# A change to a kernel

A Trainium2 kernel in Tile for eight cores. Each change is traced through the code before it is run; then its result is given, and at the end why.

## The inputs

From the reference program:

~~~python
kernel_name = 'mk_flamingo_gated_d2_seqx_r2_9564f7'
~~~

The reference program's inputs, by name, type and shape, before any split over the cores:

~~~text
x: bfloat16 [2, 1024, 512]
ctx_512: bfloat16 [2, 2048, 256]
g_xattn: bfloat16 [2]
g_ffn: bfloat16 [2]
L0_xattn_Wk: bfloat16 [512, 512]
L0_xattn_bk: bfloat16 [512]
L0_xattn_Wq: bfloat16 [512, 512]
L0_xattn_bq: bfloat16 [512]
L0_xattn_Wv: bfloat16 [512, 512]
L0_xattn_bv: bfloat16 [512]
L0_xattn_Wck: bfloat16 [256, 512]
L0_xattn_bck: bfloat16 [512]
L0_xattn_Wcq: bfloat16 [512, 512]
L0_xattn_bcq: bfloat16 [512]
L0_xattn_Wcv: bfloat16 [256, 512]
L0_xattn_bcv: bfloat16 [512]
L0_xattn_Wp: bfloat16 [512, 512]
L0_xattn_bp: bfloat16 [512]
L0_ffn_Ws: bfloat16 [512, 8]
L0_ffn_bs: bfloat16 [8]
L0_ffn_W1: bfloat16 [8, 512, 2048]
L0_ffn_b1: bfloat16 [8, 2048]
L0_ffn_W2: bfloat16 [8, 2048, 512]
L0_ffn_b2: bfloat16 [8, 512]
L1_xattn_Wq: bfloat16 [512, 512]
L1_xattn_bq: bfloat16 [512]
L1_xattn_Wk: bfloat16 [256, 512]
L1_xattn_bk: bfloat16 [512]
L1_xattn_Wv: bfloat16 [256, 512]
L1_xattn_bv: bfloat16 [512]
L1_xattn_Wo: bfloat16 [512, 512]
L1_xattn_bo: bfloat16 [512]
L1_ffn_Wr: bfloat16 [512, 8]
L1_ffn_W1: bfloat16 [8, 512, 2048]
L1_ffn_b1: bfloat16 [8, 2048]
L1_ffn_W2: bfloat16 [8, 2048, 512]
L1_ffn_b2: bfloat16 [8, 512]
~~~

## The kernel

This version passes the check below.

~~~python
import concourse.bass as bass
from concourse import mybir
from concourse.kernels.custom_comms.mesh import tile_mesh_allgather_device, tile_mesh_alltoall_device
BF = mybir.dt.bfloat16
F32 = mybir.dt.float32
I32 = mybir.dt.int32
ACTF = mybir.ActivationFunctionType
OP = mybir.AluOpType
AX = mybir.AxisListType
RG = [list(range(8))]
ALL = ("core_a", "core_b", "hbm")
HG = ("core_b", "hbm")
SCALE = 1.0 / (32.0 ** 0.5)
EPS = 1e-5
PE, ACT = mybir.EngineType.PE, mybir.EngineType.Activation
NSUB = 32
NROUND = 5
BOUND = 1e18
def input_shard_spec():
    spec = {"x": ("core_a", None, None), "ctx_512": ("core_a", None, None)}
    for n in ("Wk", "Wq", "Wv", "Wck", "Wcq", "Wcv"):
        spec["L0_xattn_" + n] = (None, HG)
    for n in ("bk", "bq", "bv", "bck", "bcq", "bcv"):
        spec["L0_xattn_" + n] = (HG,)
    for l in ("L0", "L1"):
        spec[l + "_ffn_W1"] = (ALL, None, None)
        spec[l + "_ffn_W2"] = (ALL, None, None)
        spec[l + "_ffn_b1"] = (ALL, None)
        spec[l + "_ffn_b2"] = (ALL, None)
    return spec
class K:
    pass
def kernel(tc, ins, outs):
    nc = tc.nc
    s = K()
    s.tc, s.nc, s.ins = tc, nc, ins
    order = tc.manual_schedule(engines={PE, ACT})
    with tc.sbuf_pool(name="perm", bufs=1) as perm, tc.psum_pool(name="ps", bufs=1) as ps, order:
        s.perm, s.ps, s.out = perm, ps, outs[0]
        s.res = perm.tile([128, 2, 512], F32, name="res")
        with tc.sbuf_pool(name="kv1", bufs=1) as kv1:
            s.kv1 = kv1
            s.k1T = kv1.tile([128, 4, 2048], BF, name="k1T")
            s.v1 = kv1.tile([128, 16, 512], BF, name="v1")
            s.spare = []
            with tc.sbuf_pool(name="a0", bufs=1) as a0:
                attn0(s, a0)
            with tc.sbuf_pool(name="m0", bufs=1) as m0:
                moe(s, m0, 0, 256, ACTF.Gelu_apprx_tanh)
            with tc.sbuf_pool(name="a1", bufs=1) as a1:
                attn1(s, a1)
        with tc.sbuf_pool(name="m1", bufs=1) as m1:
            moe(s, m1, 1, 512, ACTF.Gelu)
def bank(s, n):
    if n % 4 < 2:
        return psum(s, "S", [128, 2, 512], bufs=2)[:, 0, :]
    return psum(s, "YD"[n % 4 - 2], [128, 512])[:]
def idle_work(s, n, eng=None):
    for _ in range(min(n, len(s.spare))):
        s.spare.pop(0)(eng or s.nc.scalar)
def keep_warm(s, n):
    if n:
        t = psum(s, "Y", [128, 512])
    for _ in range(n):
        s.nc.tensor.matmul(t[:], lhsT=s.ones[:, 0:128], rhs=s.ones[:], start=True, stop=True)
def columns(s, t, lhsT, rhs, start, stop):
    for r in range(0, 128, 32):
        s.nc.tensor.matmul(t[r : r + 32], lhsT=lhsT[:, r : r + 32], rhs=rhs, start=start, stop=stop, tile_position=(0, r), skip_group_check=True)
def psum(s, tag, shape, dt=F32, bufs=1):
    return s.ps.tile(shape, dt, name=tag, tag=tag, bufs=bufs)
def band(s, name, dt, fill, op, keep, dims=(128,), step=1):
    nc = s.nc
    t = s.perm.tile([128, *dims], dt, name=name)
    nc.gpsimd.memset(t[:], keep)
    pat = [[step, dims[0]]] + [[0, d] for d in dims[1:]]
    nc.gpsimd.affine_select(out=t[:], in_=t[:], compare_op=op, fill=fill, base=0, pattern=pat, channel_multiplier=-1)
    return t
URGENT = ("L0_xattn_bq", "L0_xattn_bk", "L0_xattn_bcq", "L0_xattn_bck", "L0_xattn_bv", "L0_xattn_bcv")
LATER = ("L0_xattn_bp", "L1_xattn_bo", "L1_xattn_bq", "L1_xattn_bk", "L1_xattn_bv", "L0_ffn_b1", "L1_ffn_b1")
def bias_rows(s, names, eng, nm):
    rows = s.perm.tile([56, 128], BF, name="brows" + nm)
    at = {}
    r = 0
    for n in names:
        a = s.ins[n]
        a = a[0] if "b1" in n else a[:]
        c = a.shape[0] // 128
        eng.dma_start(out=rows[r : r + c, :], in_=a.rearrange("(n p) -> n p", p=128))
        at[n] = r
        r += c
    return rows, r, at
def bias_cols(s, rows, r, at, nm):
    pb = psum(s, "m", [128, 64], BF, bufs=2)
    s.nc.tensor.transpose(pb[:, 0:r], rows[0:r, :], s.ident[0:r, 0:r])
    t = s.perm.tile([128, 56], F32, name="bT" + nm)
    s.nc.vector.tensor_copy(t[:, 0:r], pb[:, 0:r])
    for n in at:
        s.bcol[n] = (t, at[n])
def consts(s):
    nc, perm = s.nc, s.perm
    s.bcol = {}
    s.ones = perm.tile([128, 512], BF, name="ones")
    nc.vector.memset(s.ones[:], 1.0)
    s.zero = perm.tile([1, 512], BF, name="zero")
    nc.vector.memset(s.zero[:], 0.0)
    s.ones_f = perm.tile([128, 128], F32, name="ones_f")
    nc.vector.memset(s.ones_f[:], 1.0)
    s.nhalf = perm.tile([128, 8], F32, name="nhalf")
    nc.vector.memset(s.nhalf[:], -0.5)
    s.dstep = perm.tile([128, NSUB - 1], F32, name="dstep")
    nc.vector.memset(s.dstep[:], -32.0)
    for lo, hi, d in ((1, 3, 2.0**-9), (3, 4, 2.0**-8), (5, 6, 2.0**-7), (9, 10, 2.0**-6), (17, 18, 2.0**-5)):
        nc.vector.memset(s.dstep[:, lo - 1 : hi - 1], -32.0 * (1.0 - d))
    s.ident = band(s, "ident", BF, 0.0, OP.is_equal, 1.0)
    s.causal = band(s, "causal", BF, 0.0, OP.is_ge, 3.0e38)
def small_loads(s):
    nc, perm, ins = s.nc, s.perm, s.ins
    s.late = bias_rows(s, LATER, nc.sync, "1")
    g = perm.tile([1, 4], BF, name="gates")
    nc.sync.dma_start(out=g[0:1, 0:2], in_=ins["g_xattn"][:].unsqueeze(0))
    nc.sync.dma_start(out=g[0:1, 2:4], in_=ins["g_ffn"][:].unsqueeze(0))
    s.g = g
    s.row = {}
    for n in ("L0_xattn_bp", "L1_xattn_bo", "L0_ffn_b2", "L1_ffn_b2", "L0_ffn_bs"):
        a = ins[n]
        d = a.shape[-1]
        t = perm.tile([1, d], BF, name="row_" + n)
        nc.sync.dma_start(out=t[:], in_=a[:] if len(a.shape) == 2 else a[:].unsqueeze(0))
        s.row[n] = t
def consts_late(s):
    nc, perm, ins = s.nc, s.perm, s.ins
    s.causalT = band(s, "causalT", BF, 3.0e38, OP.is_gt, -3.0e38)
    s.upper = band(s, "upper", BF, 0.0, OP.is_gt, 1.0)
    s.pick = band(s, "pick", BF, 0.0, OP.is_equal, 1.0, (16, 128))
    s.iota = perm.tile([128, 512], BF, name="iota")
    nc.gpsimd.iota(s.iota[:], pattern=[[1, 512]], base=-256, channel_multiplier=0, allow_small_or_imprecise_dtypes=True)
    s.kidx = perm.tile([128, 4], F32, name="kidx")
    nc.gpsimd.iota(s.kidx[:], pattern=[[128, 4]], base=-256, channel_multiplier=1, allow_small_or_imprecise_dtypes=True)
    s.cidx = perm.tile([128, NSUB - 1, 16], BF, name="cidx")
    nc.gpsimd.iota(s.cidx[:], pattern=[[1, NSUB - 1], [0, 16]], base=1, channel_multiplier=0, allow_small_or_imprecise_dtypes=True)
def gates_row(s):
    s.gt = s.perm.tile([1, 4], F32, name="gt")
    s.nc.scalar.activation(s.gt[:], s.g[:], ACTF.Tanh)
def gates(s):
    nc, perm = s.nc, s.perm
    pg = psum(s, "m", [128, 4], F32, bufs=2)
    nc.tensor.matmul(pg[:], lhsT=s.ones_f[0:1, :], rhs=s.gt[:], start=True, stop=True)
    s.gate = perm.tile([128, 4], F32, name="gate")
    nc.vector.tensor_copy(s.gate[:], pg[:])
def bias(s, n, i=0):
    t, c = s.bcol[n]
    return t[:, c + i : c + i + 1]
def load_w(s, pool, n, kc, m, eng=None, tag=None):
    t = pool.tile([128, kc, m], BF, name="w_" + n, tag=tag or "w_" + n)
    a = s.ins[n]
    a = a[0] if len(a.shape) == 3 else a[:]
    (eng or s.nc.sync).dma_start(out=t[:], in_=a.rearrange("(c p) m -> p c m", p=128))
    return t
def ln_coef(s, pool, x, n, nm):
    nc = s.nc
    st = pool.tile([128, n, 6], F32, name="st" + nm)
    mv = pool.tile([128, n, 2], F32, name="mv" + nm)
    ve = pool.tile([128, n], F32, name="ve" + nm)
    rs = pool.tile([128, n], F32, name="rs" + nm)
    for i in range(n):
        nc.vector.bn_stats(st[:, i, :], x[:, i, :])
    for i in range(n):
        nc.vector.bn_aggr(mv[:, i, :], st[:, i, :])
    nc.vector.tensor_scalar_add(ve[:], mv[:, :, 1], EPS)
    nc.gpsimd.tensor_tensor(rs[:], ve[:], s.nhalf[:, 0:n], OP.pow)
    return mv, rs
def ln_stat(s, pool, i, nm):
    if i == 0:
        s.st = pool.tile([128, 2, 6], F32, name="st" + nm)
        s.mv = pool.tile([128, 2, 2], F32, name="mv" + nm)
        s.ve = pool.tile([128, 2], F32, name="ve" + nm)
        s.rs = pool.tile([128, 2], F32, name="rs" + nm)
    s.nc.vector.bn_stats(s.st[:, i, :], s.res[:, i, :])
    s.nc.vector.bn_aggr(s.mv[:, i, :], s.st[:, i, :])
    s.nc.vector.tensor_scalar_add(s.ve[:, i : i + 1], s.mv[:, i, 1:2], EPS)
    s.nc.gpsimd.tensor_tensor(s.rs[:, i : i + 1], s.ve[:, i : i + 1], s.nhalf[:, 0:1], OP.pow)
def router_weights(s, l, pool):
    nc = s.nc
    w, bn, ws = ((s.wp, "L0_xattn_bp", s.ws[0]), (s.wo1, "L1_xattn_bo", s.ws[1]))[l]
    wT = s.kv1.tile([128, 4, 512], BF, name=f"wT{l}", tag="wT")
    hl = s.perm.tile([128, 2, 4, 8], BF, name=f"hl{l}")
    k = s.perm.tile([128, 24], F32, name=f"rk{l}")
    s.router[l] = (hl, k)
    bb = pool.tile([128, 4, 128], BF, name=f"bb{l}")
    def turn(jp):
        t = psum(s, "m", [128, 2, 512], BF, bufs=2)
        for jj in range(2):
            for c in range(4):
                nc.tensor.transpose(t[:, jj, 128 * c : 128 * c + 128], w[:, c, 256 * jp + 128 * jj : 256 * jp + 128 * jj + 128], s.ident[:])
        (nc.scalar.copy if l else nc.vector.tensor_copy)(wT[:, 2 * jp : 2 * jp + 2, :], t[:])
        if jp == 0:
            bt, bc = s.bcol[bn]
            nc.vector.tensor_copy(bb[:], bt[:, bc : bc + 4].unsqueeze(2).broadcast_to([128, 4, 128]))
    def mult():
        t = psum(s, "m", [128, 64], bufs=2)
        for c in range(4):
            for j in range(4):
                nc.tensor.matmul(t[:, 8 * c : 8 * c + 8], lhsT=wT[:, j, 128 * c : 128 * c + 128], rhs=ws[:, j, :], start=j == 0, stop=j == 3)
        for j in range(4):
            nc.tensor.matmul(t[:, 32:40], lhsT=s.ones[:, 0:128], rhs=ws[:, j, :], start=j == 0, stop=j == 3)
        for j in range(4):
            nc.tensor.matmul(t[:, 40:48], lhsT=bb[:, j, :], rhs=ws[:, j, :], start=j == 0, stop=j == 3)
        nc.tensor.matmul(t[:, 48:56], lhsT=s.ones[0:1, 0:128], rhs=s.row["L0_ffn_bs"][:], start=True, stop=True)
        nc.vector.tensor_copy(k[:], t[:, 32:56])
        hi = hl[:, 0, :, :].rearrange("p c e -> p (c e)")
        nc.vector.tensor_copy(hi, t[:, 0:32])
        nc.vector.tensor_tensor(hl[:, 1, :, :].rearrange("p c e -> p (c e)"), t[:, 0:32], hi, OP.subtract)
    return [lambda: turn(0), lambda: turn(1), mult]
def router_old(s, l, pool, parts):
    nc = s.nc
    xT = [pool.tile([128, 4, 256], BF, name=f"roT{l}{u}") for u in range(len(parts))]
    def turn(u):
        t = psum(s, "m", [128, 4, 256], BF, bufs=2)
        for i in range(2):
            for c in range(4):
                nc.tensor.transpose(t[:, c, 128 * i : 128 * i + 128], parts[u][:, i, 128 * c : 128 * c + 128], s.ident[:])
        nc.vector.tensor_copy(xT[u][:], t[:])
    def mult():
        t = psum(s, "m", [128, 2, 8], bufs=2)
        n = 4 * len(parts)
        for i in range(2):
            for q in range(n):
                nc.tensor.matmul(t[:, i, :], lhsT=xT[q // 4][:, q % 4, 128 * i : 128 * i + 128], rhs=s.ws[l][:, q % 4, :], start=q == 0, stop=q == n - 1)
        s.old = s.perm.tile([128, 2, 8], F32, name=f"old{l}")
        k = s.router[l][1]
        nc.vector.scalar_tensor_tensor(s.old[:], k[:, 8:16].unsqueeze(1).broadcast_to([128, 2, 8]), s.gate[:, l : l + 1], t[:], OP.mult, OP.add)
    return [lambda u=u: turn(u) for u in range(len(parts))] + [mult]
def router_raw(s, l, yT):
    nc = s.nc
    hl = s.router[l][0]
    t = psum(s, "m", [128, 2, 8], bufs=2)
    for i in range(2):
        for q in range(8):
            nc.tensor.matmul(t[:, i, :], lhsT=yT[:, q % 4, 128 * i : 128 * i + 128], rhs=hl[:, q // 4, q % 4, :], start=q == 0, stop=q == 7)
    s.raw = s.perm.tile([128, 2, 8], F32, name="raw")
    nc.vector.scalar_tensor_tensor(s.raw[:], t[:], s.gate[:, l : l + 1], s.old[:], OP.mult, OP.add)
def inverse(s, pool, d, nm, chk, then=None):
    nc = s.nc
    dT = pool.tile([128, 16, 32], F32, name="dT" + nm)
    nc.vector.transpose(dT[:].rearrange("p a b -> p (a b)"), d)
    r = pool.tile([128, 16], F32, name="rT" + nm)
    nc.vector.reciprocal(r[:], dT[:, :, 0])
    jk = pool.tile([128, 16], F32, name="jk" + nm)
    nc.vector.scalar_tensor_tensor(jk[:], dT[:, :, 0], 1.0, r[:], OP.mult, OP.max, accum_out=chk)
    if then is not None:
        then()
    rb = pool.tile([128, 16, 32], F32, name="rB" + nm)
    nc.vector.tensor_copy(rb[:], r[:].unsqueeze(2).broadcast_to([128, 16, 32]))
    rc = pool.tile([128, 512], F32, name="rc" + nm)
    nc.vector.transpose(rc[:], rb[:].rearrange("p a b -> p (a b)"))
    return rc
def guard_flag(s, P, chk, n):
    nc = s.nc
    jk = P.tile([128, n], F32, name="okj")
    ok = P.tile([128, 1], F32, name="ok")
    nc.vector.tensor_scalar(jk[:], chk[:], BOUND, 0.0, OP.is_le, OP.add, accum_out=ok[:])
    t = psum(s, "m", [128, 8], bufs=2)
    nc.tensor.matmul(t[0:1, 0:1], lhsT=ok[:], rhs=s.ones_f[:, 0:1], start=True, stop=True)
    flag = P.tile([1, 1], I32, name="flag")
    nc.vector.tensor_scalar(flag[:], t[0:1, 0:1], 128.0 * n - 0.5, None, OP.is_lt)
    return flag
def guard(s, flag, body):
    idle_work(s, 2)
    keep_warm(s, 2 if s.spare else 0)
    v = s.nc.values_load(flag[0:1, 0:1])
    with s.tc.If(v > 0, preferred_fallthrough_block=False):
        with s.tc.sbuf_pool(name="ex", bufs=1) as X:
            body(X)
def exact(s, P, srcs, outs, bcol):
    nc = s.nc
    hm = P.tile([128, 4], F32, name="xhm")
    hn = P.tile([128, 4], F32, name="xhn")
    nc.vector.memset(hm[:], 0.0)
    for h in range(4):
        nc.vector.memset(hm[32 * h : 32 * h + 32, h : h + 1], 1.0)
    nc.vector.tensor_scalar(hn[:], hm[:], -1.0, 1.0, OP.mult, OP.add)
    tbl = P.tile([128, 17], BF, name="xtbl")
    nc.vector.memset(tbl[:, 0:8], 3.0e38)
    nc.vector.memset(tbl[:, 8:17], -3.0e38)
    with s.tc.For_i(0, 32) as u:
        h, blk = u % 4, u // 4
        hs = P.tile([128, 2], F32, name="xhs")
        nc.vector.tensor_copy(hs[:, 0:1], hm[:, bass.ds(h, 1)])
        nc.vector.tensor_copy(hs[:, 1:2], hn[:, bass.ds(h, 1)])
        bt = P.tile([128, 1], F32, name="xbt")
        nc.vector.tensor_copy(bt[:], bcol(blk))
        yq = P.tile([128, 128], F32, name="xyq")
        for n, (qq, kk, vv, keys, diag) in enumerate(srcs):
            qm = P.tile([128, 128], BF, name="xqm")
            nc.vector.tensor_scalar(qm[:], qq[:, bass.ds(blk * 128, 128)], hs[:, 0:1], None, OP.mult)
            kk, vv = kk(blk), vv(blk)
            if diag:
                hl = P.tile([128, 2, 8], BF, name="xhl")
                nc.vector.tensor_copy(hl[:, 0, :], tbl[:, bass.ds(7 - blk, 8)])
                nc.vector.tensor_copy(hl[:, 1, :], tbl[:, bass.ds(8 - blk, 8)])
                mask = P.tile([128, 8, 128], BF, name="xmask")
                nc.vector.tensor_tensor(mask[:], s.causalT[:].unsqueeze(1).broadcast_to([128, 8, 128]), hl[:, 0, :].unsqueeze(2).broadcast_to([128, 8, 128]), OP.min)
                nc.vector.tensor_tensor(mask[:], mask[:], hl[:, 1, :].unsqueeze(2).broadcast_to([128, 8, 128]), OP.max)
            mx = P.tile([128, 2], F32, name="xmx")
            S = []
            for c in range(keys // 1024):
                t = psum(s, "S", [128, 2, 512], bufs=2)
                for b in range(2):
                    nc.tensor.matmul(t[:, b, :], lhsT=qm[:], rhs=kk[:, 1024 * c + 512 * b : 1024 * c + 512 * b + 512], start=True, stop=True)
                t = t[:].rearrange("p a b -> p (a b)")
                if diag:
                    nc.vector.tensor_tensor(t, t, mask[:].rearrange("p a b -> p (a b)"), OP.min)
                nc.vector.tensor_reduce(mx[:, c : c + 1], t, AX.X, OP.max)
                S.append(t)
            nm = P.tile([128, 1], F32, name="xnm")
            nc.vector.tensor_reduce(nm[:], mx[:, 0 : len(S)], AX.X, OP.max)
            nc.vector.tensor_scalar(nm[:], nm[:], -SCALE, None, OP.mult)
            p = P.tile([128, 2048], BF, name="xp")
            sm = P.tile([128, 2], F32, name="xsm")
            for c, t in enumerate(S):
                nc.scalar.activation(p[:, 1024 * c : 1024 * c + 1024], t, ACTF.Exp, scale=SCALE, bias=nm[:], accum_out=sm[:, c : c + 1])
            ri = P.tile([128, 1], F32, name="xri")
            nc.vector.tensor_reduce(ri[:], sm[:, 0 : len(S)], AX.X, OP.add)
            nc.vector.reciprocal(ri[:], ri[:])
            pT = P.tile([128, 8, 128], BF, name="xpT")
            y = psum(s, "Y", [128, 512])
            nt = keys // 128
            for k0 in range(0, nt, 8):
                t = psum(s, "m", [128, 8, 128], BF, bufs=2)
                for j in range(8):
                    nc.tensor.transpose(t[:, j, :], p[:, 128 * (k0 + j) : 128 * (k0 + j) + 128], s.ident[:])
                nc.vector.tensor_copy(pT[:], t[:])
                for j in range(8):
                    nc.tensor.matmul(y[:, 0:128], lhsT=pT[:, j, :], rhs=vv[:, k0 + j, :], start=k0 + j == 0, stop=k0 + j == nt - 1)
            if n == 0:
                nc.vector.tensor_scalar(yq[:], y[:, 0:128], ri[:], None, OP.mult)
            else:
                nc.vector.scalar_tensor_tensor(yq[:], y[:, 0:128], ri[:], yq[:], OP.mult, OP.add)
        yb = P.tile([128, 128], BF, name="xyb")
        nc.vector.tensor_copy(yb[:], yq[:])
        t = psum(s, "m", [128, 128], BF, bufs=2)
        nc.tensor.transpose(t[:], yb[:], s.ident[:])
        mine = P.tile([128, 128], F32, name="xyq")
        nc.vector.tensor_scalar(mine[:], t[:], bt[:], hs[:, 0:1], OP.add, OP.mult)
        for o, base in outs:
            old = P.tile([128, 128], F32, name="xold")
            nc.vector.tensor_scalar(old[:], o[:, bass.ds(blk * 128 + base, 128)], hs[:, 1:2], None, OP.mult)
            nc.vector.tensor_tensor(o[:, bass.ds(blk * 128 + base, 128)], old[:], mine[:], OP.add)
def attn0(s, P):
    nc, tc, ins = s.nc, s.tc, s.ins
    x = P.tile([128, 8, 512], BF, name="x")
    xr = ins["x"][0].rearrange("(n p) d -> p n d", p=128)
    ctx = P.tile([128, 16, 256], BF, name="ctx", tag="ctx")
    cr = ins["ctx_512"][0].rearrange("(n p) d -> p n d", p=128)
    def lx(h):
        nc.sync.dma_start(out=x[:, 2 * h : 2 * h + 2, :], in_=xr[:, 2 * h : 2 * h + 2, :])
    def lc(h):
        nc.sync.dma_start(out=ctx[:, 8 * h : 8 * h + 8, :], in_=cr[:, 8 * h : 8 * h + 8, :])
    lx(0)
    lx(1)
    lc(0)
    wck = load_w(s, P, "L0_xattn_Wck", 2, 128)
    wcv = load_w(s, P, "L0_xattn_Wcv", 2, 128)
    wcq = load_w(s, P, "L0_xattn_Wcq", 4, 128)
    lc(1)
    urgent = bias_rows(s, URGENT, nc.scalar, "0")
    consts(s)
    warm = P.tile([128, 8], F32, name="warm")
    nc.scalar.activation(warm[:], s.nhalf[:], ACTF.Exp)
    keep_warm(s, 16)
    wk = load_w(s, P, "L0_xattn_Wk", 4, 128)
    wq = load_w(s, P, "L0_xattn_Wq", 4, 128)
    wv = load_w(s, P, "L0_xattn_Wv", 4, 128)
    lx(2)
    lx(3)
    s.wk1 = load_w(s, s.kv1, "L1_xattn_Wk", 2, 512)
    s.wv1 = load_w(s, s.kv1, "L1_xattn_Wv", 2, 512)
    s.wp = load_w(s, s.perm, "L0_xattn_Wp", 4, 512)
    s.wq1 = load_w(s, s.perm, "L1_xattn_Wq", 4, 512)
    s.wo1 = load_w(s, s.perm, "L1_xattn_Wo", 4, 512)
    s.ws = [load_w(s, s.perm, "L0_ffn_Ws", 4, 8), load_w(s, s.perm, "L1_ffn_Wr", 4, 8)]
    small_loads(s)
    load_ffn(s, 0)
    xnT = P.tile([128, 4, 1024], BF, name="xnT")
    qT = P.tile([128, 1024], BF, name="qT")
    kT = P.tile([128, 1024], BF, name="kT")
    cqT = P.tile([128, 1024], BF, name="cqT")
    v = P.tile([128, 8, 128], BF, name="v")
    ctxT = s.ctxT = s.kv1.tile([128, 2, 2048], BF, name="ctxT")
    kcT = P.tile([128, 2048], BF, name="kcT")
    vc = P.tile([128, 16, 128], BF, name="vc")
    xns = {}
    def norm(h):
        xn = xns[h] = P.tile([128, 4, 512], BF, name="xn", tag="xn")
        for u in range(2):
            n0 = 4 * h + 2 * u
            mv, rs = ln_coef(s, P, x[:, n0 : n0 + 2, :], 2, f"a{h}{u}")
            for i in range(2):
                nc.vector.tensor_scalar(xn[:, 2 * u + i, :], x[:, n0 + i, :], mv[:, i, 0:1], rs[:, i : i + 1], OP.subtract, OP.mult)
    def xT(h, cp):
        t = psum(s, "m", [128, 2, 512], BF, bufs=2)
        for i in range(4):
            for cc in range(2):
                c = 2 * cp + cc
                nc.tensor.transpose(t[:, cc, 128 * i : 128 * i + 128], xns[h][:, i, 128 * c : 128 * c + 128], s.ident[:])
        if cp and h == 0:
            nc.vector.tensor_copy(xnT[:, 2, 0:512], t[:, 0, :])
            nc.scalar.copy(xnT[:, 3, 0:512], t[:, 1, :])
        else:
            nc.vector.tensor_copy(xnT[:, 2 * cp : 2 * cp + 2, 512 * h : 512 * h + 512], t[:])
    def halves(mult, done):
        t = []
        def first():
            t.append(psum(s, "m", [128, 512], bufs=2))
            mult(t[0], 0)
        def second():
            mult(t[0], 1)
            done(t[0])
        return [first, second]
    def proj(h, w, b, dst, eng="v"):
        def mult(t, u):
            for c in (2 * u, 2 * u + 1):
                columns(s, t, w[:, c, :], xnT[:, c, 512 * h : 512 * h + 512], c == 0, c == 3)
        def done(t):
            nc.vector.tensor_scalar_add(dst[:, 512 * h : 512 * h + 512], t[:], bias(s, b))
        return halves(mult, done)
    def projv(h):
        def mult(t, u):
            for i in (2 * u, 2 * u + 1):
                for c in range(4):
                    columns(s, t[:, 128 * i : 128 * i + 128], xnT[:, c, 512 * h + 128 * i : 512 * h + 128 * i + 128], wv[:, c, :], c == 0, c == 3)
        def done(t):
            nc.vector.tensor_copy(v[:, 4 * h : 4 * h + 4, :].rearrange("p i d -> p (i d)"), t[:])
        return halves(mult, done)
    def cT(g):
        t = psum(s, "m", [128, 2, 512], BF, bufs=2)
        for c in range(2):
            for i in range(4):
                nc.tensor.transpose(t[:, c, 128 * i : 128 * i + 128], ctx[:, 4 * g + i, 128 * c : 128 * c + 128], s.ident[:])
        (nc.scalar.copy if g < 1 else nc.vector.tensor_copy)(ctxT[:, :, 512 * g : 512 * g + 512], t[:])
    def ck(g):
        t = psum(s, "m", [128, 512], bufs=2)
        for c in range(2):
            columns(s, t, wck[:, c, :], ctxT[:, c, 512 * g : 512 * g + 512], c == 0, c == 1)
        if g < 1:
            nc.scalar.activation(kcT[:, 512 * g : 512 * g + 512], t[:], ACTF.Identity, bias=bias(s, "L0_xattn_bck"))
        else:
            nc.vector.tensor_scalar_add(kcT[:, 512 * g : 512 * g + 512], t[:], bias(s, "L0_xattn_bck"))
    def cv(g):
        t = psum(s, "m", [128, 4, 128], bufs=2)
        for i in range(4):
            for c in range(2):
                columns(s, t[:, i, :], ctxT[:, c, 512 * g + 128 * i : 512 * g + 128 * i + 128], wcv[:, c, :], c == 0, c == 1)
        (nc.scalar.copy if g < 1 else nc.vector.tensor_copy)(vc[:, 4 * g : 4 * g + 4, :], t[:])
    pid = nc.vector.partition_id()
    xo = P.tile([128, 2, 512], BF, name="xo")
    s.router = {}
    Q = ("L0_xattn_bq", qT)
    KK = ("L0_xattn_bk", kT)
    CQ = ("L0_xattn_bcq", cqT)
    norm(0)
    consts_late(s)
    cT(0)
    bias_cols(s, *urgent, "0")
    ck(0)
    xT(0, 0)
    xT(0, 1)
    for f in proj(0, wcq, *CQ):
        f()
    cv(0)
    def own_tokens():
        nc.vector.tensor_copy(xo[:], x[:, bass.ds((pid % 4) * 2, 2), :])
        nc.gpsimd.tensor_copy(s.res[:], xo[:])
    w0 = router_weights(s, 0, P)
    fill = []
    def more(n, fs):
        fill.extend([("", f) for f in fs[:-1]] + [(n, fs[-1])])
    for g in (1, 2, 3):
        more(f"ck{g}", [lambda g=g: cT(g), lambda g=g: ck(g)])
        more(f"cv{g}", [lambda g=g: cv(g)])
        if g == 2:
            more("n1", [lambda: norm(1)])
    more("", [lambda: xT(1, 0), lambda: xT(1, 1)])
    more("cq1", proj(1, wcq, *CQ))
    more("k0", proj(0, wk, *KK))
    more("q0", proj(0, wq, *Q))
    more("v0", projv(0))
    more("k1", proj(1, wk, *KK))
    more("q1", proj(1, wq, *Q))
    more("v1", projv(1))
    more("", [lambda: (own_tokens(), bias_cols(s, *s.late, "1"), gates_row(s))] + w0[0:2] + [lambda: gates(s), w0[2]] + router_old(s, 0, P, [xo]))
    s.spare = kv1_pieces(s)
    for _ in range(5):
        more("", [lambda p=s.spare.pop(0): [f() for f in p("m", nc.vector)]])
    done = {"cq0"}
    done |= {"ck0", "cv0"}
    def pop():
        if fill:
            n, f = fill.pop(0)
            f()
            done.add(n)
    def need(n):
        while n not in done:
            pop()
    bvs = P.tile([128, 1], F32, name="bvs")
    nc.vector.tensor_add(bvs[:], bias(s, "L0_xattn_bv"), bias(s, "L0_xattn_bcv"))
    ydup = P.tile([128, 8, 256], BF, name="ydup", tag="xn")
    chk = P.tile([128, 4], F32, name="chk")
    ysb = P.tile([128, 2, 512], F32, name="ysb")
    steps = []
    for qc, kind in ((0, 1), (1, 1), (0, 0), (1, 0)):
        n = 16 if kind else 4 * qc + 4
        for kt in range(n):
            off = 0 if kind else max(0, kt * 128 - qc * 512)
            for hp in range(2):
                steps.append((qc, kind, kt, hp, off, kt == 0, kt == n - 1))
    pairs = len(steps) // 2
    acc = {}
    def last_sums():
        w = [(lambda eng, f=f: f()) for f in router_weights(s, 1, s.kv1)]
        kv = [(lambda eng, f=f: [g() for g in f("S", eng)]) for f in s.spare]
        s.spare = w[0:2] + kv[0:4] + w[2:3] + kv[4:]
        idle_work(s, 4)
        s.flag = guard_flag(s, P, chk, 4)
    def finish_job(qc, kind):
        y, d = acc.pop((qc, kind))
        c = 2 * qc + kind
        yc = P.tile([128, 512], F32, name="yc")
        e = nc.vector if c == 2 else nc.gpsimd
        (nc.scalar.copy if c == 2 else nc.vector.tensor_copy)(yc[:], y[:])
        rc = inverse(s, P, d[:], "0", chk[:, c : c + 1], last_sums if c == 2 else None)
        if kind:
            e.tensor_tensor(ysb[:, qc, :], yc[:], rc[:], OP.mult)
            e.tensor_tensor(ysb[:, qc, :], ysb[:, qc, :], bvs[:].broadcast_to([128, 512]), OP.add)
        else:
            e.tensor_tensor(yc[:], yc[:], rc[:], OP.mult)
            o = [ydup[:, u + 2 * qc : u + 2 * qc + 2, :].rearrange("p j t -> p (j t)") for u in (0, 4)]
            e.tensor_tensor(o[0], yc[:], ysb[:, qc, :], OP.add)
            e.tensor_copy(o[1], o[0])
    keep_warm(s, 5)
    with tc.sbuf_pool(name="pp", bufs=6) as PP:
        live = {}
        def score(i):
            qc, kind, kt, hp, off, first, last = steps[i]
            if kind == 0:
                need("k%d" % qc)
                need("q%d" % qc)
                kk, qq = kT, qT
            else:
                need("cq%d" % qc)
                need("ck%d" % (kt // 4))
                kk, qq = kcT, cqT
            S = psum(s, "S", [128, 2, 512], bufs=2)
            p = PP.tile([128, 2, 512], BF, name="p")
            for hh in range(2):
                r = 32 * (2 * hp + hh)
                nc.tensor.matmul(S[:, hh, off:512], lhsT=kk[r : r + 32, 128 * kt : 128 * kt + 128],
                                 rhs=qq[r : r + 32, 512 * qc + off : 512 * qc + 512], start=True, stop=True, tile_position=(r, 0))
            nc.scalar.activation(p[:, :, off:512], S[:, :, off:512], ACTF.Exp, scale=SCALE)
            if kind == 0 and 128 * kt >= 512 * qc:
                nc.vector.tensor_tensor(p[:, :, off : off + 128], p[:, :, off : off + 128],
                                        s.causal[:].unsqueeze(1).broadcast_to([128, 2, 128]), OP.min)
            live[i] = p
        def values(j):
            qc, kind, kt, _, off, first, last = steps[2 * j]
            if kind == 0:
                need("v%d" % qc)
                vv = v
            else:
                need("cv%d" % (kt // 4))
                vv = vc
            if (qc, kind) not in acc:
                acc[qc, kind] = (psum(s, "Y", [128, 512]), psum(s, "D", [128, 512]))
            y, d = acc[qc, kind]
            ph = [live[2 * j], live[2 * j + 1]]
            for h in range(4):
                r = 32 * h
                nc.tensor.matmul(y[r : r + 32, off:512], lhsT=vv[:, kt, r : r + 32], rhs=ph[h // 2][:, h % 2, off:512], start=first, stop=last, tile_position=(0, r))
            for h in range(4):
                r = 32 * h
                nc.tensor.matmul(d[r : r + 32, off:512], lhsT=s.ones[:, 0:32], rhs=ph[h // 2][:, h % 2, off:512], start=first, stop=last, tile_position=(0, r))
            if last:
                finish_job(qc, kind)
        for j in range(pairs + 1):
            if j < pairs:
                score(2 * j)
                score(2 * j + 1)
            if j:
                values(j - 1)
            if j < pairs and not steps[2 * j][4]:
                pop()
        while fill:
            pop()
    def redo(X):
        yflat = ydup[:].rearrange("p j t -> p (j t)")
        exact(s, X, [(qT, lambda b: kT, lambda b: v, 1024, True), (cqT, lambda b: kcT, lambda b: vc, 2048, False)],
              [(yflat, 0), (yflat, 1024)], lambda b: bvs[:])
    guard(s, s.flag, redo)
    recv = P.tile([128, 8, 256], BF, name="yrecv", tag="ctx")
    tile_mesh_alltoall_device(tc, recv[:], ydup[:], replica_groups=RG)
    own = P.tile([128, 4, 256], BF, name="yown")
    idle_work(s, 4)
    nc.vector.tensor_copy(own[:], recv[:, bass.ds((pid // 4) * 4, 4), :])
    proj_res(s, own, s.wp, "L0_xattn_bp", 0)
def proj_res(s, yT, w, b, l):
    nc = s.nc
    for i in range(2):
        t = psum(s, "m", [128, 512], bufs=2)
        nc.tensor.matmul(t[:], lhsT=s.ones[0:1, 0:128], rhs=s.row[b][:], start=True, stop=False)
        for c in range(4):
            nc.tensor.matmul(t[:], lhsT=yT[:, c, 128 * i : 128 * i + 128], rhs=w[:, c, :], start=False, stop=c == 3)
        nc.vector.scalar_tensor_tensor(s.res[:, i, :], t[:], s.gate[:, l : l + 1], s.res[:, i, :], OP.mult, OP.add)
        ln_stat(s, s.perm, i, f"m{l}")
    router_raw(s, l, yT)
    if l == 0:
        idle_work(s, 4)
    keep_warm(s, 12 if l else 4)
def load_ffn(s, l, after=None):
    s.ffn = []
    for n, kc, m in (("W1", 4, 2048), ("W2", 16, 512)):
        t = s.perm.tile([128, kc, m], BF, name=f"w_L{l}_{n}", tag="ffn" + n)
        if after is not None:
            s.nc.vector.tensor_copy(t[0:1, 0, 0:1], after)
        s.nc.sync.dma_start(out=t[:], in_=s.ins[f"L{l}_ffn_{n}"][0].rearrange("(c p) m -> p c m", p=128))
        s.ffn.append(t)
def moe(s, P, l, k, gelu):
    nc, tc = s.nc, s.tc
    res = s.res
    nk = k // 128
    mv, rs = s.mv, s.rs
    rk = s.router[l][1]
    ng = P.tile([128, 2, 8], F32, name="ng")
    nl = P.tile([128, 2, 8], F32, name="nl")
    for i in range(2):
        nc.vector.scalar_tensor_tensor(ng[:, i, :], rk[:, 0:8], mv[:, i, 0:1], s.raw[:, i, :], OP.mult, OP.subtract)
    for i in range(2):
        if l == 0:
            nc.vector.scalar_tensor_tensor(nl[:, i, :], ng[:, i, :], rs[:, i : i + 1], rk[:, 16:24], OP.mult, OP.subtract)
        else:
            nc.vector.tensor_scalar(nl[:, i, :], ng[:, i, :], rs[:, i : i + 1], None, OP.mult)
    mn = P.tile([128, 2], F32, name="mn")
    nc.vector.tensor_reduce(mn[:], nl[:], AX.X, OP.min)
    le = P.tile([128, 2, 8], F32, name="le")
    sm = P.tile([128, 2], F32, name="sm")
    for i in range(2):
        nc.scalar.activation(le[:, i, :], nl[:, i, :], ACTF.Exp, scale=-1.0, bias=mn[:, i : i + 1], accum_out=sm[:, i : i + 1])
    dummy = P.tile([128, 8], F32, name="dummy")
    nc.vector.reciprocal(sm[:], sm[:])
    pr = P.tile([128, 8, 2], F32, name="pr")
    nc.vector.tensor_tensor(pr[:].rearrange("p e i -> p i e"), le[:], sm[:].unsqueeze(2).broadcast_to([128, 2, 8]), OP.mult)
    pv = P.tile([128, 8, 2], F32, name="pv")
    tile_mesh_alltoall_device(tc, pv[:], pr[:], replica_groups=RG)
    xb = P.tile([128, 2, 512], BF, name="xb")
    nb = P.tile([128, 2], F32, name="nb")
    nc.gpsimd.tensor_tensor(nb[:], mv[:, :, 0], rs[:], OP.mult)
    nc.gpsimd.tensor_scalar(nb[:], nb[:], -1.0, None, OP.mult)
    for i in range(2):
        nc.scalar.activation(xb[:, i, :], res[:, i, :], ACTF.Identity, bias=nb[:, i : i + 1], scale=rs[:, i : i + 1])
    xall = P.tile([128, 8, 1024], BF, name="xall")
    tile_mesh_allgather_device(tc, xall[:], xb[:].rearrange("p i d -> p (i d)"), "R p f -> S p R f", replica_groups=RG)
    pv2 = pv[:].rearrange("p r i -> p (r i)")
    idle_work(s, 4)
    pbc, parts = spread(s, P, "p", pr[:].rearrange("p e i -> p (e i)"), nc.scalar.copy)
    nt = NSUB - 1
    w = P.tile([128, 16], F32, name="w0")
    ub = P.tile([128, 16], BF, name="ub0")
    nc.vector.tensor_scalar(ub[:], pv2, float(NSUB), None, OP.mult)
    nc.vector.tensor_scalar(w[:], pv2, float(NSUB), None, OP.mult)
    for rnd in range(NROUND):
        ge = P.tile([128, nt, 16], BF, name="ge", bufs=2)
        nc.vector.tensor_tensor(ge[:], ub[:].unsqueeze(1).broadcast_to([128, nt, 16]), s.cidx[:], OP.is_ge)
        cnt = psum(s, "m", [128, nt], bufs=2)
        for j in range(16):
            nc.tensor.matmul(cnt[:], lhsT=s.ones[:, 0:128], rhs=ge[:, :, j], start=j == 0, stop=j == 15)
        parts.pop(0)()
        idle_work(s, 1)
        keep_warm(s, 2 * l)
        if rnd == 3:
            nc.scalar.activation(dummy[:], le[:, 0, :], gelu)
        w32 = P.tile([128, 16], F32, name="w32", bufs=2)
        nc.vector.tensor_scalar(w32[:], w[:], float(NSUB), None, OP.mult)
        num = P.tile([128, 1], F32, name="num", bufs=2)
        jk = P.tile([128, nt], F32, name="jkc", bufs=2)
        nc.vector.scalar_tensor_tensor(jk[:], cnt[:], float(k), s.dstep[:], OP.is_ge, OP.mult, accum_out=num[:])
        if rnd < NROUND - 1:
            ub = P.tile([128, 16], BF, name="ub", bufs=2)
            nc.vector.tensor_scalar(ub[:], w32[:], num[:], None, OP.add)
        w = P.tile([128, 16], F32, name="w", bufs=2)
        nc.vector.tensor_scalar(w[:], w32[:], num[:], None, OP.add)
    sel = P.tile([128, 16], BF, name="sel")
    nc.vector.tensor_scalar(sel[:], w[:], 0.0, None, OP.is_ge)
    cum = P.tile([128, 16], F32, name="cum")
    nc.vector.tensor_tensor_scan(cum[:], s.ones_f[:, 0:16], sel[:], 0.0, OP.mult, OP.add)
    exc = P.tile([128, 16], BF, name="exc")
    nc.vector.tensor_tensor(exc[:], cum[:], sel[:], OP.subtract)
    if l:
        pw = psum(s, "m", [128, 16], bufs=2)
        nc.tensor.matmul(pw[:], lhsT=s.ones[:, 0:128], rhs=exc[:], start=True, stop=True)
        wi = P.tile([1, 16], I32, name="wi")
        nc.vector.tensor_scalar(wi[:], pw[0:1, :], float(k - 128), None, OP.min)
    pp = psum(s, "m", [128, 16], bufs=2)
    nc.tensor.matmul(pp[:], lhsT=s.upper[:], rhs=sel[:], start=True, stop=False)
    nc.tensor.matmul(pp[:], lhsT=s.ones[:, 0:128], rhs=exc[:], start=False, stop=True)
    far = P.tile([128, 16], F32, name="far")
    nc.vector.tensor_scalar(far[:], sel[:], -8192.0, 8192.0 - 256.0, OP.mult, OP.add)
    ni = 4 if l else 2
    pos = P.tile([128, 8, ni], F32, name="pos")
    pos2 = P.tile([128, 16], F32, name="pos2")
    nc.vector.tensor_tensor(pos2[:], pp[:], far[:], OP.add)
    nc.gpsimd.tensor_copy(pos[:, :, 0:2], pos2[:].rearrange("p (r i) -> p r i", i=2))
    if l:
        nc.scalar.copy(pos[:, :, 2:4], pw[:].rearrange("p (r i) -> p r i", i=2))
    posw = P.tile([128, 8, ni], F32, name="posw")
    tile_mesh_alltoall_device(tc, posw[:], pos[:], replica_groups=RG)
    if l:
        kt0 = P.tile([128, 8, 2], F32, name="kt0")
        nc.vector.tensor_scalar(kt0[:], posw[:, :, 2:4], 128.0, None, OP.is_ge)
        nc.vector.scalar_tensor_tensor(kt0[:], posw[:, :, 2:4], 256.0, kt0[:], OP.is_ge, OP.add)
        slot = P.tile([128, 8, 2], F32, name="slot")
        nc.vector.scalar_tensor_tensor(slot[:], kt0[:], -128.0, posw[:, :, 0:2], OP.mult, OP.add)
        ri = P.tile([1, 16], I32, name="ri")
        nc.vector.tensor_scalar(ri[:], kt0[0:1].rearrange("p r i -> p (r i)"), 2048.0, None, OP.mult)
        posw = slot
    posw2 = posw[:].rearrange("p r i -> p (r i)")
    n = 128 if l else k
    oh = P.tile([128, 16, n], BF, name="oh")
    at = pos2[:]
    if l:
        rel = P.tile([128, 16], F32, name="rel")
        nc.vector.tensor_scalar(rel[:], pw[:], float(k - 128), None, OP.min)
        nc.vector.tensor_tensor(rel[:], pos2[:], rel[:], OP.subtract)
        at = rel[:]
    for t in range(16):
        nc.vector.tensor_scalar(oh[:, t, :], s.iota[:, 0:n], at[:, t : t + 1], None, OP.is_equal)
    g = [bank(s, c) for c in range(4)]
    where = [slice(0, k)] * 16
    if l:
        for c in range(4):
            nc.tensor.matmul(g[c][:, 0:k], lhsT=s.ones[0:1, 0:128], rhs=s.zero[:], start=True, stop=False, skip_group_check=True)
        _, v = nc.values_load_multi_w_load_instructions(wi[0:1, :], engines=(PE,), min_val=0, max_val=k - 128,
                                                        skip_runtime_bounds_check_because="a prefix count, cut at the maximum")
        where = [bass.ds(v[t], 128) for t in range(16)]
    for cs in ((0,), (1,), (2,), (3,)) if l else ((0, 1), (2, 3)):
        for t in range(16):
            for c in cs:
                nc.tensor.matmul(g[c][:, where[t]], lhsT=xall[:, t // 2, 512 * (t % 2) + 128 * c : 512 * (t % 2) + 128 * c + 128],
                                 rhs=oh[:, t, :], start=l == 0 and t == 0, stop=t == 15, skip_group_check=l == 1)
    xsT = P.tile([128, 4, k], BF, name="xsT")
    for c in range(4):
        (nc.scalar.copy if c % 2 else nc.vector.tensor_copy)(xsT[:, c, :], g[c][:, 0:k])
    w1, w2 = s.ffn
    hT = P.tile([128, 16, k], BF, name="hT")
    cw = P.tile([128, 2, 2048], BF, name="cw")
    for f in range(16):
        t = bank(s, f)[:, 0:k]
        for c in range(4):
            nc.tensor.matmul(t, lhsT=w1[:, c, 128 * f : 128 * f + 128], rhs=xsT[:, c, :], start=c == 0, stop=c == 3)
        nc.scalar.activation(hT[:, f, :], t, gelu, bias=bias(s, f"L{l}_ffn_b1", f))
        if f == 1:
            posb, parts = spread(s, P, "q", posw2, nc.vector.tensor_copy)
        if f % 2 and parts:
            parts.pop(0)()
        if f == 11:
            for kt in range(2):
                nc.vector.scalar_tensor_tensor(cw[:, kt, :], posb[:], s.kidx[:, kt : kt + 1], pbc[:], OP.is_equal, OP.mult)
    gate = s.gate[:, 2 + l : 3 + l]
    b2 = s.row[f"L{l}_ffn_b2"]
    def second(kt, t, c0, c1):
        nc.tensor.matmul(t, lhsT=s.ones[0:1, 0:128], rhs=b2[:, c0:c1], start=True, stop=False)
        for f in range(16):
            nc.tensor.matmul(t, lhsT=hT[:, f, 128 * kt : 128 * kt + 128], rhs=w2[:, f, c0:c1], start=False, stop=f == 15)
    def send(dst, t, nm, stream):
        eo = P.tile([128, t.shape[-1]], BF, name="eo" + nm, bufs=2)
        nc.scalar.copy(eo[:], t)
        tile_mesh_allgather_device(tc, dst, eo[:], "R p f -> S p R f", replica_groups=RG, stream=stream)
    if l == 0:
        rcv = [P.tile([128, 8, 512], BF, name=f"rcv{kt}") for kt in range(2)]
        for kt in range(2):
            t = psum(s, "YD"[kt], [128, 512])
            second(kt, t[:], 0, 512)
            send(rcv[kt][:], t[:], "", "ab"[kt])
        nc.scalar.activation(dummy[:], hT[:, 15, 0:8], ACTF.Exp)
        acc = [bank(s, 2 * i) for i in range(2)]
        for kt in range(2):
            for i in range(2):
                for e in range(8):
                    nc.tensor.matmul(acc[i], lhsT=cw[:, kt, 256 * e + 128 * i : 256 * e + 128 * i + 128], rhs=rcv[kt][:, e, :],
                                     start=kt == 0 and e == 0, stop=kt == 1 and e == 7)
        for i in range(2):
            nc.vector.scalar_tensor_tensor(res[:, i, :], acc[i], gate, res[:, i, :], OP.mult, OP.add)
            ln_stat(s, s.perm, i, "b")
        return
    rcv = [P.tile([128, 4, 8, 256], BF, name=f"rcv{h}") for h in range(2)]
    for kt in range(4):
        if kt == 2:
            _, first = nc.values_load_multi_w_load_instructions(ri[0:1, :], engines=(PE,), min_val=0, max_val=4096,
                                                                skip_runtime_bounds_check_because="one of 0, 2048 and 4096")
        if kt < 3:
            t = psum(s, "D" if kt % 2 else "Y", [128, 512])
            second(kt, t[:], 0, 512)
            for h in range(2):
                send(rcv[h][:, kt], t[:, 256 * h : 256 * h + 256], f"{h}", "ab"[h])
        else:
            for h in range(2):
                t = psum(s, "m", [128, 256], bufs=2)
                second(kt, t[:], 256 * h, 256 * h + 256)
                send(rcv[h][:, kt], t[:], f"{h}", "ab"[h])
    for h in range(2):
        flat = rcv[h][:].rearrange("p k e d -> p (k e d)")
        for i in range(2):
            acc = bank(s, 2 * h + i)[:, 0:256]
            for w in range(2):
                for e in range(8):
                    nc.tensor.matmul(acc, lhsT=cw[:, w, 256 * e + 128 * i : 256 * e + 128 * i + 128],
                                     rhs=flat[:, bass.ds(first[2 * e + i] + (2048 * w + 256 * e), 256)], start=w == 0 and e == 0, stop=w == 1 and e == 7)
            fin = P.tile([128, 256], BF, name=f"fin{i}{h}")
            nc.vector.scalar_tensor_tensor(fin[:], acc, gate, res[:, i, 256 * h : 256 * h + 256], OP.mult, OP.add)
            every = P.tile([128, 8, 256], BF, name=f"every{i}{h}")
            tile_mesh_allgather_device(tc, every[:], fin[:], "R p f -> S p R f", replica_groups=RG, stream="ab"[i])
            for b in range(2):
                o = s.out[b].rearrange("(r i p) d -> i p r d", i=2, p=128)[i]
                nc.sync.dma_start(out=o[:, :, 256 * h : 256 * h + 256], in_=every[:, 4 * b : 4 * b + 4, :])
def spread(s, P, nm, col, copy):
    nc = s.nc
    cb = P.tile([128, 16], BF, name="cb" + nm)
    rT = P.tile([16, 128], BF, name="rT" + nm)
    dst = P.tile([128, 2048], BF, name="bc" + nm)
    def turn():
        copy(cb[:], col)
        t = psum(s, "m", [128, 128], BF, bufs=2)
        nc.tensor.transpose(t[0:16, :], cb[:], s.ident[:])
        copy(rT[:], t[0:16, :])
    def part(u):
        t = psum(s, "m", [128, 512], bufs=2)
        for j in range(4):
            nc.tensor.matmul(t[:, 128 * j : 128 * j + 128], lhsT=s.pick[0:16, 4 * u + j, :], rhs=rT[:], start=True, stop=True)
        copy(dst[:, 512 * u : 512 * u + 512], t[:])
    return dst, [turn] + [lambda u=u: part(u) for u in range(4)]
def kv1_pieces(s):
    nc = s.nc
    def split(tag, eng, mult, out, b):
        t = []
        def mm(t, lhsT, rhs, c):
            if tag == "m":
                columns(s, t, lhsT, rhs, c == 0, c == 1)
            else:
                nc.tensor.matmul(t, lhsT=lhsT, rhs=rhs, start=c == 0, stop=c == 1)
        def first():
            t.append(psum(s, tag, [128, 2, 512] if tag == "S" else [128, 512], bufs=2))
            t[0] = t[0][:, 0, :] if tag == "S" else t[0][:]
            mult(t[0], 0, mm)
        def second():
            mult(t[0], 1, mm)
            if eng is nc.scalar:
                nc.scalar.activation(out, t[0], ACTF.Identity, bias=b()) if b else nc.scalar.copy(out, t[0])
            elif b:
                nc.vector.tensor_scalar_add(out, t[0], b())
            else:
                nc.vector.tensor_copy(out, t[0])
        return [first, second]
    def key(m, g):
        def mult(t, c, mm):
            mm(t, s.wk1[:, c, 128 * m : 128 * m + 128], s.ctxT[:, c, 512 * g : 512 * g + 512], c)
        return lambda tag, eng: split(tag, eng, mult, s.k1T[:, m, 512 * g : 512 * g + 512], lambda: bias(s, "L1_xattn_bk", m))
    def val(i):
        def mult(t, c, mm):
            mm(t, s.ctxT[:, c, 128 * i : 128 * i + 128], s.wv1[:, c, :], c)
        return lambda tag, eng: split(tag, eng, mult, s.v1[:, i, :], None)
    return [key(m, g) for g in range(4) for m in range(4)] + [val(i) for i in range(16)]
def attn1(s, P):
    nc, tc = s.nc, s.tc
    res = s.res
    load_ffn(s, 1, s.res[0:1, 1, 0:1])
    mv, rs = s.mv, s.rs
    xb = P.tile([128, 2, 512], BF, name="xb1")
    xT = P.tile([128, 4, 256], BF, name="xT1")
    qT = P.tile([128, 4, 256], BF, name="q1T")
    hi = P.tile([128, 2, 512], BF, name="hi")
    lo = P.tile([128, 2, 512], BF, name="lo")
    yT = P.tile([128, 4, 256], BF, name="y1T")
    chk = P.tile([128, 2], F32, name="chk1")
    live = {}
    steps = [(mp, kt, rp) for mp in range(2) for kt in range(16) for rp in range(2)]
    acc = {}
    for i in range(2):
        nc.vector.tensor_scalar(xb[:, i, :], res[:, i, :], mv[:, i, 0:1], rs[:, i : i + 1], OP.subtract, OP.mult)
    with tc.sbuf_pool(name="pp1", bufs=9) as PP:
        def query(m):
            t = psum(s, "m", [128, 256], bufs=2)
            for c in range(4):
                columns(s, t, s.wq1[:, c, 128 * m : 128 * m + 128], xT[:, c, :], c == 0, c == 3)
            nc.vector.tensor_scalar_add(qT[:, m, :], t[:], bias(s, "L1_xattn_bq", m))
        def score(i):
            mp, kt, rp = steps[i]
            if i % 3 < 2:
                S = psum(s, "S", [128, 2, 2, 256], bufs=2)
                S = [S[:, rr] for rr in range(2)], S
            else:
                S = [psum(s, "m", [128, 2, 256], bufs=2)[:] for _ in range(2)], None
            p = PP.tile([128, 2, 2, 256], BF, name="p1")
            for mm in range(2):
                for rr in range(2):
                    r = 32 * (2 * rp + rr)
                    m = 2 * mp + mm
                    nc.tensor.matmul(S[0][rr][:, mm, :], lhsT=s.k1T[r : r + 32, m, 128 * kt : 128 * kt + 128], rhs=qT[r : r + 32, m, :],
                                     start=True, stop=True, tile_position=(r, 0))
            live[i] = p, S
        def expo(i):
            p, (parts, whole) = live[i]
            if whole is not None:
                nc.scalar.activation(p[:], whole[:], ACTF.Exp, scale=SCALE)
            else:
                for rr in range(2):
                    nc.scalar.activation(p[:, rr], parts[rr], ACTF.Exp, scale=SCALE)
        def values(j):
            mp, kt, _ = steps[2 * j]
            first, last = kt == 0, kt == 15
            if first:
                acc[mp] = psum(s, "Y", [128, 2, 256]), psum(s, "D", [128, 2, 256])
            y, d = acc[mp]
            for heads in (0,), (1, 2, 3):
                for mm in range(2):
                    m = 2 * mp + mm
                    for h in heads:
                        r = 32 * h
                        nc.tensor.matmul(y[r : r + 32, mm, :], lhsT=s.v1[:, kt, 128 * m + r : 128 * m + r + 32], rhs=live[2 * j + h // 2][0][:, h % 2, mm, :],
                                         start=first and mm == 0, stop=last, tile_position=(0, r), skip_group_check=True)
            for h in range(4):
                r = 32 * h
                nc.tensor.matmul(d[r : r + 32, :, :], lhsT=s.ones[:, 0:32], rhs=live[2 * j + h // 2][0][:, h % 2, :, :], start=first, stop=last, tile_position=(0, r))
        def last_sums():
            keep_warm(s, 5)
            s.flag = guard_flag(s, P, chk, 2)
        def finish(mp):
            y, d = acc[mp]
            yf = P.tile([128, 2, 256], F32, name="yf1", bufs=2)
            (nc.scalar.copy if mp else nc.vector.tensor_copy)(yf[:], y[:])
            rc = inverse(s, P, d[:].rearrange("p a b -> p (a b)"), "1", chk[:, mp : mp + 1], last_sums if mp else None)
            nc.vector.tensor_tensor(yf[:].rearrange("p a b -> p (a b)"), yf[:].rearrange("p a b -> p (a b)"), rc[:], OP.mult)
            for mm in range(2):
                m = 2 * mp + mm
                nc.vector.tensor_scalar_add(yT[:, m, :], yf[:, mm, :], bias(s, "L1_xattn_bv", m))
        idle_work(s, len(s.spare))
        for i in range(2):
            t = psum(s, "m", [128, 4, 128], BF, bufs=2)
            for c in range(4):
                nc.tensor.transpose(t[:, c, :], xb[:, i, 128 * c : 128 * c + 128], s.ident[:])
            (nc.scalar.copy if i else nc.vector.tensor_copy)(xT[:, :, 128 * i : 128 * i + 128], t[:])
        nc.scalar.copy(hi[:], res[:])
        nc.gpsimd.tensor_tensor(lo[:], res[:], hi[:], OP.subtract)
        query(0)
        query(1)
        score(0)
        score(1)
        expo(0)
        expo(1)
        fill = [lambda: query(2), lambda: query(3)] + router_old(s, 1, P, [hi, lo])
        n = len(steps) // 2
        for j in range(1, n + 2):
            if j < n:
                for i in (2 * j, 2 * j + 1):
                    score(i)
                for i in (2 * j, 2 * j + 1):
                    expo(i)
            if j >= 2:
                values(j - 2)
                if fill and j % 3 == 0:
                    fill.pop(0)()
                if j - 2 == n // 2 - 1:
                    finish(0)
        finish(1)
        keep_warm(s, 6)
    def redo(X):
        def keys(b):
            t = X.tile([128, 2048], BF, name="xk")
            nc.vector.tensor_copy(t[:], s.k1T[:].rearrange("p m t -> p (m t)")[:, bass.ds((b // 2) * 2048, 2048)])
            return t
        def vals(b):
            t = X.tile([128, 16, 128], BF, name="xv")
            nc.vector.tensor_copy(t[:], s.v1[:, :, bass.ds((b // 2) * 128, 128)])
            return t
        bt, bc = s.bcol["L1_xattn_bv"]
        exact(s, X, [(qT[:].rearrange("p m t -> p (m t)"), keys, vals, 2048, False)], [(yT[:].rearrange("p m t -> p (m t)"), 0)],
              lambda b: bt[:, bass.ds(b // 2 + bc, 1)])
    guard(s, s.flag, redo)
    proj_res(s, yT, s.wo1, "L1_xattn_bo", 1)
~~~

## The check

Each version is built for the chip and then run in the instruction-level simulator with its race detector on. The run must end, and the outputs must be finite and agree with the reference within bounds. A version can fail by a data race, a semaphore race, a deadlock, NaN or inf, wrong values, a read of memory that it has not written, or a refusal by the build. The simulator fills memory that was never written with NaN and refuses most reads of bytes that still belong to an earlier tile. Tile gives a tile its slot at its first write; tiles of one tag take their slots in the order in which the code first writes them, while other ready work may be reordered; a deadlock over slots is found when the kernel is built.

## Change 1, to the kernel above

~~~diff
--- before.py
+++ after.py
@@ -471,7 +471,7 @@
     def own_tokens():
         nc.vector.tensor_copy(xo[:], x[:, bass.ds((pid % 4) * 2, 2), :])
         nc.gpsimd.tensor_copy(s.res[:], xo[:])
-    w0 = router_weights(s, 0, P)
+    w0, old = router_weights(s, 0, P), router_old(s, 0, P, [xo])
     fill = []
     def more(n, fs):
         fill.extend([("", f) for f in fs[:-1]] + [(n, fs[-1])])
@@ -488,9 +488,9 @@
     more("k1", proj(1, wk, *KK))
     more("q1", proj(1, wq, *Q))
     more("v1", projv(1))
-    more("", [lambda: (own_tokens(), bias_cols(s, *s.late, "1"), gates_row(s))] + w0[0:2] + [lambda: gates(s), w0[2]] + router_old(s, 0, P, [xo]))
+    more("", [lambda: (own_tokens(), bias_cols(s, *s.late, "1"), gates_row(s))] + w0[0:2] + [lambda: gates(s)] + old[0:1])
     s.spare = kv1_pieces(s)
-    for _ in range(5):
+    for _ in range(7):
         more("", [lambda p=s.spare.pop(0): [f() for f in p("m", nc.vector)]])
     done = {"cq0"}
     done |= {"ck0", "cv0"}
@@ -519,7 +519,7 @@
     def last_sums():
         w = [(lambda eng, f=f: f()) for f in router_weights(s, 1, s.kv1)]
         kv = [(lambda eng, f=f: [g() for g in f("S", eng)]) for f in s.spare]
-        s.spare = w[0:2] + kv[0:4] + w[2:3] + kv[4:]
+        s.spare = w[0:2] + kv[0:4] + [lambda eng, f=f: f() for f in (w0[2], old[1])] + w[2:3] + kv[4:]
         idle_work(s, 4)
         s.flag = guard_flag(s, P, chk, 4)
     def finish_job(qc, kind):
@@ -599,7 +599,7 @@
     recv = P.tile([128, 8, 256], BF, name="yrecv", tag="ctx")
     tile_mesh_alltoall_device(tc, recv[:], ydup[:], replica_groups=RG)
     own = P.tile([128, 4, 256], BF, name="yown")
-    idle_work(s, 4)
+    idle_work(s, 6)
     nc.vector.tensor_copy(own[:], recv[:, bass.ds((pid // 4) * 4, 4), :])
     proj_res(s, own, s.wp, "L0_xattn_bp", 0)
 def proj_res(s, yT, w, b, l):
~~~

### Trace

1. The diff, hunk by hunk.
 - `w0, old = router_weights(s, 0, P), router_old(s, 0, P, [xo])`: the layer 0 closures are built earlier. Tiles named: `wT0` (pool `kv1`, tag `wT`), `hl0`, `rk0`, `bb0`, `roT00`.
 - The `more("", ...)` line drops `w0[2]` (mult) and `old[1]` (mult) and keeps the two turns, `gates` and `old[0]`.
 - `range(5)` becomes `range(7)`: two more key/value pieces go into `fill`.
 - `last_sums`: `w0[2]` and `old[1]` enter `s.spare` after `kv[0:4]` and before `w[2:3]`.
 - `idle_work(s, 4)` becomes 6 after the all-to-all.

2. Count of `fill`. Before: 9 for ck/cv, 1 for n1, 2 for xT, 2 for cq1, 12 for the k/q/v projections, giving 26; then 1+2+2+2 = 7, then 5, total 38. After: 26 + (1+2+1+1 = 5) + 7 = 38. Pops in the loop happen where `off` is 0: 16 + 16 + 1 + 5 = 38, the last at pair 36 of 44. So `fill` is empty before the last job, and both layer 0 turns have written `wT0` before `last_sums`.

3. Does the order of users still hold for the remaining data? `s.spare` starts with 32 pieces, 7 go to `fill`, 25 remain as `kv`. The new list is w[0], w[1], kv[0..3], w0[2], old[1], w[2], kv[4..24]. `last_sums` pops four: w[0], w[1], kv[0], kv[1]. `guard` pops two: kv[2], kv[3]. The changed call pops six: w0[2], old[1], w[2], kv[4], kv[5], kv[6]. Only then comes `proj_res`, whose `router_raw` reads `hl0` and `s.old`. Both names are set by then, and `old[1]` reads `rk0` after w0[2] writes it. `s.gate` was written in `fill`. `s.router[0]` is set when `router_weights` is called, so the lookup holds. The lambdas accept `eng`. These values are in order.

4. What else does w0[2] read? Its lines: `lhsT=wT[:, j, 128 * c : 128 * c + 128]`, where `wT` is the closure's `wT0`, plus `bb0`, `ws[0]`, `s.ones` and the `bs` row. `bb0` sits in pool `a0`, still open at that point. `wT0` is different: `wT = s.kv1.tile([128, 4, 512], BF, name=f"wT{l}", tag="wT")`, and `kv1` has `bufs=1`. So `wT0` and `wT1` share one slot.

5. Who writes `wT1` first, and when? `router_weights(s, 1, s.kv1)` only names it; the first write is in w[0], `turn(0)`: `(nc.scalar.copy if l else nc.vector.tensor_copy)(wT[:, 2 * jp : 2 * jp + 2, :], t[:])`, a ScalarE copy for l = 1. That is popped first in `last_sums`. The slot comes free only after every accessor of `wT0`, and these now include the 16 matmuls of w0[2], written six list entries later. In the code before the change, w0[2] ran from `fill`, ahead of `last_sums`, so the slot was free.

6. Can the w0[2] matmuls run ahead of the copy? `order = tc.manual_schedule(engines={PE, ACT})` fixes the written order on TensorE and ScalarE. TensorE: transposes of w[0] and w[1] (into two `m` tiles), kv[0], kv[1], the flag matmul, kv[2], kv[3], then w0[2]. ScalarE: copy to `wT1` for w[0], copy for w[1], then the kv copies.

7. The wait chain by hand. ScalarE stands at the first `wT1` copy until w0[2] has read `wT0`. TensorE fills `m` with w[0] and w[1]; both slots wait for those ScalarE copies. kv[0] and kv[1] take the two `S` slots, whose evacuation is on ScalarE behind the copy. `guard_flag` then asks for an `m` tile, which is not free, so TensorE cannot pass. w0[2] itself also needs an `m` tile. Even with unlimited PSUM, the `wT` slot alone makes w0[1-layer] wait for a later reader of its predecessor. The cycle is closed.

8. Could overwriting happen instead, with stale weights read? The slot is assigned at first write after release of the earlier tile, so the write waits rather than overtaking; wrong values are not reached.

9. The remaining changes: two more pieces with tag `m` on `nc.vector` follow the same form as the five before them, and read `wk1` and `ctxT`, loaded and written earlier (`ctxT` by cT(1..3) early in `fill`). The named tiles are unchanged in number and shape, so no space grows.

10. Forecast: the certain fault on every schedule is the single `wT` slot: `wT1` is written first by w[0], while `wT0` is still to be read by w0[2] placed behind it. The build should report a slot deadlock, before any numerical effect.

Verdict before the run: it deadlocks (chance of passing: 3 in 100).

### Result

The version deadlocked.

~~~text
concourse.bass_interp.DeadlockException: Deadlock detected!
Tile wT1_1795 (needed by I-1808, InstTensorCopy from kernel.py::195) is waiting for a slot of tag 'wT' of pool 'kv1' (bufs=1); all of that tag's slots are held by wT0_367.
Tile m_1831 (needed by I-1832, InstMatmult from kernel.py::263) is waiting for a slot of tag 'm' (without tag= or offset=, a tile's tag is its name) of pool 'ps' (bufs=2); all of that tag's slots are held by m_1799, m_1810.
If the tiles on a line above must be live at the same time, raise bufs= for their tag or give some of them another tag.
Core 0, ins I-1819, InstTensorCopy from kernel.py::195 deadlocked waiting for instruction I-1808, InstTensorCopy from kernel.py::195 to start in instruction I-1819
Core 0, ins I-1823, InstActivation from kernel.py::855 deadlocked waiting for instruction I-1819, InstTensorCopy from kernel.py::195 to start in instruction I-1823
Core 0, ins I-1827, InstActivation from kernel.py::855 deadlocked waiting for instruction I-1823, InstActivation from kernel.py::855 to start in instruction I-1827
Core 0, ins I-1834, InstTensorScalarPtr from kernel.py::265 deadlocked waiting for instruction I-1832, InstMatmult from kernel.py::263 to complete in instruction I-1834
Core 0, ins I-1844, InstMatmult from kernel.py::847 deadlocked waiting for instruction I-1832, InstMatmult from kernel.py::263 to start in instruction I-1844
Core 0, ins I-1845, InstMatmult from kernel.py::847 deadlocked waiting for instruction I-1844, InstMatmult from kernel.py::847 to start in instruction I-1845
Core 0, ins I-1846, InstActivation from kernel.py::855 deadlocked waiting for instruction I-1845, InstMatmult from kernel.py::847 to complete in instruction I-1846
Core 0, ins I-1846, InstActivation from kernel.py::855 deadlocked waiting for instruction I-1827, InstActivation from kernel.py::855 to start in instruction I-1846
[cut]
~~~

## Trying a fix

Steps 5 and 7 found it: I-1808 is the first copy into wT1_1795, wT0_367 holds the only `wT` slot, and I-1832 is `guard_flag`'s matmul, with m_1799 and m_1810 held. The repair queues `w0[2]` before `w[0]`, costing no space and keeping both mults after the all-to-all.

~~~diff
--- before.py
+++ after.py
@@ -520,5 +520,5 @@
         w = [(lambda eng, f=f: f()) for f in router_weights(s, 1, s.kv1)]
         kv = [(lambda eng, f=f: [g() for g in f("S", eng)]) for f in s.spare]
-        s.spare = w[0:2] + kv[0:4] + [lambda eng, f=f: f() for f in (w0[2], old[1])] + w[2:3] + kv[4:]
+        s.spare = kv[0:6] + [lambda eng, f=f: f() for f in (w0[2], old[1])] + w + kv[6:]
         idle_work(s, 4)
         s.flag = guard_flag(s, P, chk, 4)
~~~

`last_sums` pops kv[0] to kv[3], `guard` pops kv[4] and kv[5], and the six later pops take `w0[2]`, `old[1]`, all three of `w` and kv[6]. The last reads of `wT0` on TensorE then precede the first write of `wT1`, a ScalarE copy, and each `m` and `S` tile has an evacuation that waits only on earlier work. No space is added. `router_raw` still finds its operands. The risk left is a hidden second fault in the moved pieces, which looks small. Chance of passing: 92 in 100.

The patched version passed the check.

The run confirms that the build and race checks accept the new list order and that the values agree; the patched version was not run on a chip. It cures the fault and keeps the change's aim: `w0[2]` and `old[1]` still follow the all-to-all. It gives up the early place of `w[0:2]`, which kv[0] to kv[5] now fill before the `If`. The code shows no other place to mend.

## Why change 1 failed

`wT0` and `wT1` share the one slot of tag `wT`, which passes on only after every access to its earlier tile. The rule comes from slot allocation, and both runs bear it out. In the starting kernel `w0[2]` ran from `fill`, before `last_sums` queued the copies into `wT1`, so its reads of `wT0` always lay ahead of them.

On a chip. The build stops while the instructions are being ordered, so no program exists and nothing reaches a chip.

The trace in hindsight. The forecast was right, by the real cause; steps 4 to 6 and the wait chain in step 7 as far as the `m` tile of `guard_flag` decided it.

Step 1 is loose on one point: only `router_old` is built earlier. The call `router_weights(s, 0, P)` already stood on that line.

Step 2 is false in part. Its sums, 26 and 38, hold, but "the last at pair 36 of 44" is wrong. With 16 + 16 pairs, then 4 and 8, the zero offsets of the last job are its pairs 1 to 5, so the last pop is at pair 41 of 44. "So `fill` is empty before the last job" is therefore false too: it empties during that job, though still before `last_sums`, which runs after the job's last pair.

Step 7's "Even with unlimited PSUM, the `wT` slot alone" does not follow from its reason: a wait for a later reader is no cycle by itself. In the message the cycle closes through the missing `m` tile and TensorE's written order. No run had more PSUM, so whether another path would close it is not settled.

To carry over. When a deferred closure is moved later in a work list, find the pool tag of every tile it still reads, and look for an entry now ahead of it that first writes the tile which needs that slot: the next tile of the tag with `bufs=1`. That write waits for the closure's read. It is a deadlock where the read in turn waits for that write, for example through an engine's written order or through another slot.
